# A change to a kernel

A Trainium2 kernel in raw Bass. Each change is traced through the code before it is run; then its result is given, and at the end why.

## The inputs

From the reference program:

~~~python
kernel_name = 'mk_recurrent_d1_jaxref_r8_36e326'
~~~

The reference program's inputs, by name, type and shape:

~~~text
L0_attn_x: float32 [16, 256, 128]
L0_attn_W_in: float32 [3, 128, 128]
L0_attn_b_in: float32 [3, 128]
L0_attn_params_log: float32 [3, 128]
L0_attn_W_mid: float32 [2, 128, 128]
L0_attn_b_mid: float32 [2, 128]
L0_attn_w1_w: float32 [128, 128]
L0_attn_w1_b: float32 [128]
L0_attn_w2_w: float32 [128, 128]
L0_attn_w2_b: float32 [128]
L0_attn_ln_g: float32 [128]
L0_attn_ln_b: float32 [128]
L0_ffn_W1: float32 [8, 128, 512]
L0_ffn_W2: float32 [8, 512, 128]
L0_ffn_Wg: float32 [128, 8]
L0_ffn_bg: float32 [8]
~~~

## The kernel

This version passes the check below. Parts that the changes do not touch are left out, as marked.

~~~python
from contextlib import ExitStack
import concourse.bass as bass
from concourse import mybir
P = 128
F32 = mybir.dt.float32
F32R = mybir.dt.float32r
BF16 = mybir.dt.bfloat16
I32 = mybir.dt.int32
ALU = mybir.AluOpType
ACT = mybir.ActivationFunctionType
AX_X = mybir.AxisListType.X
CH = 4
EPS = 1e-5
TWO_PI = 6.283185307179586
TWO_PI_HI = 6.28125
TWO_PI_LO = TWO_PI - TWO_PI_HI
def lru_moe(nc, x, W_small, columns, rows, W1, W2, Wg, bg, out):
    B, T, D = x.shape
    _, E, H = W1.shape
    NB = B * T // (P * CH)
    NT = NB * CH
    K = T // CH
    HALF = NB // 2
    BPH = B // 2
    COLS = BPH * K
    HC = H // P
    NTILE = NT + E - 1
    NTOK = B * T
    RW = D + 4
    RING = 4
    NBLK = 2 * CH
    EARLY = 6
    HEAD = 10
    ROUNDS = (NTILE - 2 - HEAD) // RING
    NWORD = -(-NTILE // RING)
    WCH = H
    NWCH = E * H // WCH
    UP_DMA = 4
    ACT_J = CH - 1
    WARM = 8
    XB = 4
    PAIRS = NB // 2
    assert EARLY > CH and EARLY % 4 == 2 and D == P and K * 2 == P and H == 512 and E == 8 and NB == 8 and HEAD % RING == 2
    xs_dram = nc.dram_tensor("sorted_rows", (NTILE * P, RW), F32, kind="Internal").ap()
    gate_dram = nc.dram_tensor("gate_rows", (NTOK + RING * P, D), F32, kind="Internal").ap()
    ctx = ExitStack()
    with ctx:
        def sb(name, shape, dt=F32):
            return ctx.enter_context(nc.sbuf_tensor(name, shape, dt))
        def sem(name):
            return ctx.enter_context(nc.semaphore(name))
        bank = [ctx.enter_context(nc.psum_tensor(f"bank{i}", [P, 512], F32)) for i in range(8)]
        x_sb = sb("x_sb", [P, NB, CH, D])
        xn = sb("xn", [P, NT, RW])
        x_h = sb("x_h", [P, CH, NB * P], F32R)
# ... lines 56 to 66 left out
        w1b_c, w2b_c = cols_sb[:, 8:9], cols_sb[:, 9:10]
        g_row = sb("g_row", [P, D])
        b_row = sb("b_row", [P, D])
        bg_row = sb("bg_row", [P, E])
        ident = sb("ident", [P, P])
        tri = sb("tri", [P, P], BF16)
        ones_b = sb("ones_b", [P, P], BF16)
        neg_half = sb("neg_half", [P, HALF])
        eps_c = sb("eps_c", [P, 1])
        e_minus = sb("e_minus", [P, E])
        tile_at = sb("tile_at", [P, NTILE])
        pexp = sb("pexp", [P, 3])
        mag = sb("mag", [P, 2])
        ang = sb("ang", [P, 6])
        angi = sb("angi", [P, 1], I32)
        pw = sb("pw", [P, 3, 2, CH + 1])
# ... lines 83 to 104 left out
        fmv = sb("fmv", [P, NT, 2])
        fveps = sb("fveps", [P, NT])
        fnmean = sb("fnmean", [P, NT])
        frstd = sb("frstd", [P, NT])
        fnmr = sb("fnmr", [P, NT])
# ... lines 110 to 119 left out
        token = sb("token", [P, NTILE], I32)
        rot = sb("rot", [P, 4, COLS])
        ra, rb, rc, rd = rot[:, 0, :], rot[:, 1, :], rot[:, 2, :], rot[:, 3, :]
        tabt = rot[:, 0, 0:4 * (K // 2 + 1)].rearrange("p (a b k) -> p a b k", a=2, b=2)
        ones_f = rot[:, 3, 0:E * (NT + 1)]
        carry = sb("carry", [P, 2, NB * P])
        s_sb = sb("s_sb", [P, NB, CH, D])
        fill = sb("fill", [P, RING, RW])
        v_h = sb("v_h", [P, CH, 2, D], F32R)
        v_l = sb("v_l", [P, CH, 2, D], F32R)
        xs_in = sb("xs_in", [P, RING, RW])
        xs_h = sb("xs_h", [P, 2, P], F32R)
        xs_l = sb("xs_l", [P, 2, P], F32R)
        ht = sb("ht", [P, 2, H])
        th = sb("th", [P, 2, D])
        gate = sb("gate", [P, RING, D])
        blk = sb("blk", [P, 8, COLS])
        outT, g1, yT = blk[:, 0:4, :], blk[:, 4:6, :], blk[:, 6:8, :]
        hid = blk[:, EARLY % 4:EARLY % 4 + 2, :]
        early = blk[:, :, :].rearrange("p a b -> p (a b)")
        def part(at, *shape):
            n = 1
            for d in shape:
                n *= d
            names = " ".join("abc"[:len(shape)])
            return early[:, at:at + n].rearrange(f"p ({names}) -> p {names}", **dict(zip("abc", shape)))
        tv = part(0, CH - 1, 2, D)
        tvp = part(768, CH - 1, 2, D)
        wtmp = part(1536, 2, CH, D)
        lg = part(2816, NT, E)
        posm = part(2816, E, NT)
        cand = part(3072, NT, E)
        aug = part(3328, E, NT + 1)
        base = part(3592, E, NT + 1)
        onehot = early[:, 3856:3856 + E * NT // 2].bitcast(BF16).rearrange("p (e n) -> p e n", e=E)
        tcmp = part(768, NTILE, E - 1)
        m_0 = part(0, D)[:, :]
        x_in = [sem(f"x_in{i}") for i in range(NB)]
        par_in = sem("par_in")
        win_in = sem("win_in")
        wmid_in = sem("wmid_in")
        row_in = sem("row_in")
# ... lines 162 to 167 left out
        dve_step = sem("dve_step")
        act_step = sem("act_step")
        fill_ready = sem("fill_ready")
        eps_ready = sem("eps_ready")
        filled = sem("filled")
        wgH_ready = sem("wgH_ready")
        wgL_ready = sem("wgL_ready")
# ... lines 175 to 188 left out
        bc_ready = sem("bc_ready")
# ... lines 190 to 206 left out
        tex_ready = sem("tex_ready")
# ... lines 208 to 217 left out
        ytok_ready = sem("ytok_ready")
        fstat_ready = sem("fstat_ready")
        frstd_ready = sem("frstd_ready")
        row_ready = sem("row_ready")
        sorted_out = sem("sorted_out")
# ... lines 223 to 226 left out
        up_done = sem("up_done")
        hid_ready = sem("hid_ready")
        hT_done = sem("hT_done")
        ht_ready = sem("ht_ready")
        down_done = sem("down_done")
        th_ready = sem("th_ready")
        gate_ready = sem("gate_ready")
        gate_out = [sem(f"gate_out{i}") for i in range(RING)]
        gate_ld = [sem(f"gate_ld{i}") for i in range(NB)]
        early_ready = sem("early_ready")
        sn_ready = sem("sn_ready")
        half0_ready = sem("half0_ready")
        half1_ready = sem("half1_ready")
        stored = sem("stored")
        ps_wT = bank[4]
        ps_vT = [bank[4], bank[6]]
        ps_x = [bank[0], bank[1], bank[7], bank[5]]
        ps_lg = bank[2]
        ps_rt = bank[3]
        ps_v = [[bank[4], bank[5]], [bank[6], bank[7]]]
        ps_m, ps_mb = bank[0], bank[1]
        ps_o = [bank[0], bank[1]]
        ps_1 = [bank[2], bank[3]]
        ps_2 = [bank[6], bank[7]]
        ps_y = [bank[4], bank[5]]
        ps_xs = [bank[0], bank[2]]
        ps_up = [bank[1], bank[3]]
        ps_hT = [bank[6], bank[7]]
        ps_dn = [bank[4], bank[5]]
        x_dram = x.rearrange("b t d -> (b t) d").rearrange("(g p j) d -> g p j d", p=P, j=CH)
        out_dram = out.rearrange("b t d -> (b t) d").rearrange("(g p j) d -> g p j d", p=P, j=CH)
        gate_v = gate_dram[0:NTOK, :].rearrange("(g p j) d -> g p j d", p=P, j=CH)
        gate_in = xn[:, :, 0:D].rearrange("p (g j) d -> p g j d", j=CH)
        up_dram, down_dram = W1.rearrange("d e h -> d (e h)"), W2.rearrange("p e c d -> p (e c d)")
        def bk(ap):
            return ap.rearrange("p (b k) -> p b k", k=K)
        def over_b(tab):
            return tab.unsqueeze(1).broadcast_to([P, BPH, K])
        def s_blk(b):
            hf, j = divmod(b, CH)
            return s_sb[:, hf * HALF:(hf + 1) * HALF, j, :]
        def q3(ap):
            return ap.rearrange("p (q d) -> p q d", d=D)
        block = ctx.enter_context(nc.Block())
        @block.sync
        def _(sp):
            for bb in range(NB):
                sp.dma_start(x_sb[:, bb, :, :], x_dram[bb]).then_inc(x_in[bb], 16)
                if bb == 1:
                    sp.dma_start(wg[:, :], Wg).then_inc(win_in, 16)
            sp.dma_start(w_small[:, 3:7, :], W_small[:, 3:7, :]).then_inc(wmid_in, 16)
            sp.dma_start(bg_row[:, :], bg.rearrange("(a d) -> a d", a=1).broadcast_to([P, E])).then_inc(row_in, 16)
            sp.dma_start(g_row[:, :], rows[0:1, :].broadcast_to([P, D])).then_inc(row_in, 16)
            sp.dma_start(b_row[:, :], rows[1:2, :].broadcast_to([P, D])).then_inc(row_in, 16)
            sp.wait_ge(fill_ready, 1)
            rounds = NTILE // RING
            whole = rounds * RING * P
            for u in range(RING):
                sp.dma_start(xs_dram[0:whole, :].rearrange("(i u p) c -> u p i c", u=RING, p=P)[u],
                             fill[:, u, :].unsqueeze(1).broadcast_to([P, rounds, RW])).then_inc(filled, 16)
            sp.dma_start(xs_dram[whole:NTILE * P, :].rearrange("(u p) c -> p u c", p=P),
                         fill[:, 0:NTILE - rounds * RING, :]).then_inc(filled, 16)
            for i in range(UP_DMA):
                cols = slice(i * E * H // UP_DMA, (i + 1) * E * H // UP_DMA)
                sp.dma_start(up_l[:, cols].bitcast(F32), up_dram[:, cols]).then_inc(up_in[i], 16)
            sp.dma_start(down_w[:, :], down_dram).then_inc(down_in, 16)
            sp.wait_ge(sorted_out, 16 * NT)
            def load(t, r):
                sp.dma_start(xs_in[:, r, :], xs_dram[bass.ds(t * P, P), :]).then_inc(xs_ld[r], 16)
            for t in range(RING):
                load(t, t)
            rounds = NTILE // RING - 1
            with sp.Fori(0, rounds) as i:
                for u in range(RING):
                    sp.wait_ge(xsL_ready, i * RING + u + 1)
                    load(i * RING + u + RING, u)
            for t in range((rounds + 1) * RING, NTILE):
                sp.wait_ge(xsL_ready, t - RING + 1)
                load(t, t % RING)
            for r in range(RING):
                sp.wait_ge(gate_out[r], 16 * ((NTILE - r + RING - 1) // RING))
            for bb in [*range(HALF, NB), *range(HALF)]:
                sp.dma_start(gate_in[:, bb, :, :], gate_v[bb]).then_inc(gate_ld[bb], 16)
            for bb in range(HALF):
                sp.wait_ge(half0_ready, bb + 1)
                sp.dma_start(out_dram[bb], x_sb[:, bb, :, :]).then_inc(stored, 16)
            for j in range(CH):
                sp.wait_ge(half1_ready, j + 1)
                sp.dma_start(out_dram[HALF:NB, :, j, :].rearrange("g p d -> p g d"),
                             x_sb[:, HALF:NB, j, :]).then_inc(stored, 16)
            sp.wait_ge(stored, 16 * (HALF + CH))
        @block.gpsimd
        def _(pool):
            G = nc.gpsimd
            count = [0]
            def mark(ins):
                count[0] += 1
                ins.then_inc(pool_step, 1)
            def link(ins):
                mark(ins)
                pool.wait_ge(pool_step, count[0])
            mark(G.memset(ident[:], 0.0))
            mark(G.memset(tri[:], 1.0))
            mark(G.memset(fill[:], 0.0))
            G.memset(neg_half[:], -0.5)
            mark(G.memset(pw[:, :, :, 0:1], 0.0))
            mark(G.memset(tab[:, :, 0:1], 0.0))
            G.memset(eps_c[:], EPS).then_inc(eps_ready, 1)
            for i in range(RING):
                G.memset(eights[:, i:i + 1], float(E ** i))
# ... lines 337 to 353 left out
            def normalise(bb):
                pool.wait_ge(rstd_ready, bb // 2 + 1)
                for j in range(ACT_J, CH):
                    n = bb * CH + j
                    last = G.tensor_scalar(xn[:, n, 0:D], x_sb[:, bb, j, :], mv[:, n, 0:1], rstd[:, n:n + 1],
                                           ALU.subtract, ALU.mult)
                last.then_inc(xnp_ready, 1)
# ... lines 361 to 370 left out
            def extend_pw(n):
                extend(pw, [pwt[:, i, :, 0:2 * (n + 1)].rearrange("p a (c l) -> p a c l", c=2) for i in range(2)], n)
# ... lines 373 to 409 left out
            G.tensor_tensor(bm[:], bm[:], bin_c[:, 2:3], ALU.add).then_inc(table_ready, 1)
            pool.wait_ge(filled, 16 * (RING + 1))
            pool.wait_ge(slot_ready, 1)
            for n in range(NT):
                G.indirect_dma_start(out=xs_dram, out_offset=bass.IndirectOffsetOnAxis(ap=slot[:, n:n + 1], axis=0),
                                     in_=xn[:, n, :], in_offset=None).then_inc(sorted_out, 16)
            def inverse_std(b, done):
                n = slice(b * HALF, (b + 1) * HALF)
                mark(G.tensor_scalar(fveps[:, n], fmv[:, n, 1], EPS, None, ALU.add))
                link(G.tensor_scalar(fnmean[:, n], fmv[:, n, 0], -1.0, None, ALU.mult))
                link(G.tensor_tensor(frstd[:, n], fveps[:, n], neg_half[:], ALU.pow))
                G.tensor_tensor(fnmr[:, n], fnmean[:, n], frstd[:, n], ALU.mult).then_inc(done, 1)
            def normalise_s(j):
                pool.wait_ge(frstd_ready, j + 1)
                for q in range(HALF):
                    n = j * HALF + q
                    mark(G.tensor_scalar(s_blk(j)[:, q, :], s_blk(j)[:, q, :], frstd[:, n:n + 1], fnmr[:, n:n + 1],
                                         ALU.mult, ALU.add))
            def affine(j, row, op):
                pool.wait_ge(pool_step, count[0])
                mark(G.tensor_tensor(s_blk(j), s_blk(j), row[:].unsqueeze(1).broadcast_to([P, HALF, D]), op))
            pool.wait_ge(row_ready, 2)
            for j in range(EARLY - 2):
                pool.wait_ge(fstat_ready, j + 1)
                inverse_std(j, frstd_ready)
            normalise_s(0)
            affine(0, g_row, ALU.mult)
            affine(0, b_row, ALU.add)
            for t in range(NTILE):
# ... lines 439 to 441 left out
                if t < 2:
                    pool.wait_ge(fstat_ready, EARLY - 1 + t)
                    inverse_std(EARLY - 2 + t, frstd_ready)
                j, stage_of = divmod(t + 3, 5)
                if 0 < j < EARLY:
                    if stage_of == 0:
                        normalise_s(j)
                    elif stage_of == 2:
                        affine(j, g_row, ALU.mult)
                    elif stage_of == 4 and j < EARLY - 1:
                        affine(j, b_row, ALU.add)
                    elif stage_of == 4:
                        pool.wait_ge(pool_step, count[0])
                        G.tensor_tensor(s_blk(j), s_blk(j), b_row[:].unsqueeze(1).broadcast_to([P, HALF, D]),
                                        ALU.add).then_inc(early_ready, 1)
            def combine(bb):
                pool.wait_ge(gate_ld[bb], 16)
                link(G.tensor_tensor(s_sb[:, bb, :, :], s_sb[:, bb, :, :], gate_in[:, bb, :, :], ALU.mult))
                G.tensor_tensor(x_sb[:, bb, :, :], x_sb[:, bb, :, :], s_sb[:, bb, :, :],
                                ALU.add).then_inc(half0_ready, 1)
            pool.wait_ge(pool_step, count[0])
            for bb in range(HALF):
                combine(bb)
            for k in range(EARLY, NBLK):
                pool.wait_ge(fstat_ready, k + 1)
                inverse_std(k, frstd_ready)
        @block.scalar
        def _(act):
            S = nc.scalar
            act.dma_start(cols_sb[:, :], columns).then_inc(par_in, 16)
            act.dma_start(w_small[:, 0:3, :], W_small[:, 0:3, :]).then_inc(win_in, 16)
            act.wait_ge(par_in, 16)
            S.activation(pexp[:], plog, ACT.Exp).then_inc(act_step, 1)
            act.wait_ge(act_step, 1)
            S.activation(mag[:, 0:1], pexp[:, 0:1], ACT.Exp, scale=-1.0)
            S.activation(mag[:, 1:2], pexp[:, 0:1], ACT.Exp, scale=-float(CH)).then_inc(exp_ready, 1)
            act.wait_ge(win_in, 32)
            S.copy(wg_h, wg[:]).then_inc(wgH_ready, 1)
# ... lines 480 to 483 left out
            def deviation(pair):
                act.wait_ge(stat_ready, 2 * pair + 2)
                n = slice(2 * pair * CH, 2 * (pair + 1) * CH)
                S.activation(std[:, n], mv[:, n, 1], ACT.Sqrt, bias=eps_c[:, 0:1]).then_inc(std_ready, 1)
            def normalise(bb):
                act.wait_ge(rstd_ready, bb // 2 + 1)
                for j in range(ACT_J):
                    n = bb * CH + j
                    last = S.activation(xn[:, n, 0:D], x_sb[:, bb, j, :], ACT.Identity,
                                        bias=nmr[:, n:n + 1], scale=rstd[:, n:n + 1])
                last.then_inc(xn_ready, 1)
            def upper_x(bb):
                act.wait_ge(xT_done, bb + 1)
                S.copy(x_h[:, :, bb * P:(bb + 1) * P],
                       ps_x[bb % XB][:, :].rearrange("p (j c) -> p j c", j=CH)).then_inc(xH_ready, 1)
# ... lines 499 to 511 left out
            act.wait_ge(lam_ready, 1)
            S.mul(decay[:], pw[:, 1, 1, 0:1].broadcast_to([P, COLS]), mag[:, 1:2]).then_inc(decay_ready, 1)
            act.wait_ge(row_in, 16 * 3)
            S.mul(g_row[:], g_row[:], 0.5).then_inc(row_ready, 1)
            S.mul(b_row[:], b_row[:], 0.5).then_inc(row_ready, 1)
            act.wait_ge(wmid_in, 16)
            for l in range(1, CH + 1):
# ... lines 519 to 527 left out
            S.copy(m_h[:, 1:CH, :], ps_m[:, D:CH * D]).then_inc(mH_ready, 1)
            def block_step(b, first, last):
                if b <= last:
                    act.wait_ge(o_done, b + 1)
                    if b >= 4:
                        act.wait_ge(y_ready, b - 3)
                    if b == 1:
                        act.wait_ge(tex_ready, 1)
                    S.activation(outT[:, b % 4, :], ps_o[b % 2][:, :], ACT.Identity,
                                 bias=obias[:, b % CH:b % CH + 1]).then_inc(outT_ready, 1)
                k = b - 1
                if first <= k <= last:
                    act.wait_ge(w1_done, k + 1)
                    if k >= 2:
                        act.wait_ge(w2_done, k - 1)
                    S.activation(g1[:, k % 2, :], ps_1[k % 2][:, :], ACT.Gelu,
                                 bias=w1b_c[:, 0:1]).then_inc(g1_ready, 1)
                k = b - 3
                if first <= k <= last:
                    act.wait_ge(yT_done, k + 1)
                    S.copy(s_blk(k), q3(ps_y[k % 2][:, :])).then_inc(ytok_ready, 1)
            for b in range(EARLY + 1):
                block_step(b, 0, EARLY - 1)
            def step(t, s):
                if s + 1 < NTILE:
                    act.wait_ge(xsT_done, t + 2)
                    S.copy(xs_h[:, (s + 1) % 2, :], ps_xs[(s + 1) % 2][:, 0:P]).then_inc(xsH_ready, 1)
                if s < NTILE:
                    act.wait_ge(up_done, t + 1)
                    if s >= 2:
                        act.wait_ge(hT_done, t - 1)
                    S.activation(hid[:, s % 2, :], ps_up[s % 2][:, :], ACT.Gelu_apprx_tanh).then_inc(hid_ready, 1)
                if 0 <= s - 1 < NTILE:
                    act.wait_ge(hT_done, t)
                    if s >= 3:
                        act.wait_ge(down_done, t - 2)
                    S.copy(ht[:, (s - 1) % 2, :], ps_hT[(s - 1) % 2][:, :]).then_inc(ht_ready, 1)
                if s == NTILE + 1:
                    block_step(EARLY, EARLY, NBLK - 1)
                if s >= 2:
                    act.wait_ge(down_done, t - 1)
                    S.activation(th[:, s % 2, :], ps_dn[s % 2][:, 0:D], ACT.Tanh, scale=0.5).then_inc(th_ready, 1)
            act.wait_ge(xsT_done, 1)
            S.copy(xs_h[:, 0, :], ps_xs[0][:, 0:P]).then_inc(xsH_ready, 1)
            block_step(EARLY + 1, 0, EARLY - 1)
            for t in range(HEAD):
                step(t, t)
                if t == 0:
                    block_step(EARLY + 2, 0, EARLY - 1)
            with act.Fori(0, ROUNDS) as i:
                for u in range(RING):
                    step(i * RING + HEAD + u, HEAD + u)
            for t in range(HEAD + ROUNDS * RING, NTILE + 2):
                step(t, t)
            def normalise_s(k):
                act.wait_ge(frstd_ready, k + 1)
                for q in range(HALF):
                    n = k * HALF + q
                    last = S.activation(s_blk(k)[:, q, :], s_blk(k)[:, q, :], ACT.Identity,
                                        bias=fnmr[:, n:n + 1], scale=frstd[:, n:n + 1])
                last.then_inc(sn_ready, 1)
            for b in range(EARLY + 1, NBLK + 3):
                block_step(b, EARLY, NBLK - 1)
                if EARLY <= b - 4 < NBLK - 1:
                    normalise_s(b - 4)
        @block.vector
        def _(dve):
            V = nc.vector
            count = [0]
            def mark(ins):
                count[0] += 1
                ins.then_inc(dve_step, 1)
            def settle():
                dve.wait_ge(dve_step, count[0])
            def link(ins):
                mark(ins)
                settle()
            def lower(dst, whole, upper):
                return V.tensor_tensor(dst, whole, upper.bitcast(F32), ALU.subtract)
            def stats(bb):
                dve.wait_ge(x_in[bb], 16)
                for j in range(CH):
                    mark(V.bn_stats(st[:, bb * CH + j, :], x_sb[:, bb, j, :]))
                settle()
                for j in range(CH):
                    last = V.bn_aggr(mv[:, bb * CH + j, :], st[:, bb * CH + j, :])
                last.then_inc(stat_ready, 1)
            def lower_x(bb):
                dve.wait_ge(xH_ready, bb + 1)
                lower(x_l[:, :, bb * P:(bb + 1) * P], ps_x[bb % XB][:, :].rearrange("p (j c) -> p j c", j=CH),
                      x_h[:, :, bb * P:(bb + 1) * P]).then_inc(xL_ready, 1)
            def inverse_std(pair):
                dve.wait_ge(std_ready, pair + 1)
                n = slice(2 * pair * CH, 2 * (pair + 1) * CH)
                link(V.reciprocal(rstd[:, n], std[:, n]))
                V.scalar_tensor_tensor(out=nmr[:, n], in0=mv[:, n, 0], scalar=-1.0, in1=rstd[:, n],
                                       op0=ALU.mult, op1=ALU.mult).then_inc(rstd_ready, 1)
# ... lines 625 to 676 left out
            V.tensor_tensor(onehot, pick[:].unsqueeze(1).broadcast_to([P, E, NT]),
                            e_minus[:].unsqueeze(2).broadcast_to([P, E, NT]), ALU.is_equal).then_inc(onehot_ready, 1)
            dve.wait_ge(count_done, 1)
            before = ps_rt[:, 0:E * NT].rearrange("p (e n) -> p e n", e=E)
# ... lines 681 to 692 left out
            def rotate(hf):
                vr, vi = ps_v[hf]
                br, bi = vbias[:, 0:1], vbias[:, 1:2]
                dve.wait_ge(vin_done, 2 * hf + 2)
                if hf:
                    dve.wait_ge(carry_ready, 2 * hf)
                for dst, src, b, tb in ((ra, vr, br, cosk), (rb, vi, bi, sink), (rc, vi, bi, cosk), (rd, vr, br, sink)):
                    last = V.scalar_tensor_tensor(out=bk(dst), in0=bk(src[:]), scalar=b, in1=over_b(tb),
                                                  op0=ALU.add, op1=ALU.mult)
                last.then_inc(rot_ready, 1)
            def scan(hf):
                dve.wait_ge(rot_ready, hf + 1)
                mark(V.tensor_tensor(ra, ra, rb, ALU.add))
                link(V.tensor_tensor(rc, rc, rd, ALU.subtract))
                mark(V.tensor_tensor_scan(rb, decay[:], ra, 0.0, ALU.mult, ALU.add))
                mark(V.tensor_tensor_scan(rd, decay[:], rc, 0.0, ALU.mult, ALU.add))
            def rotate_back_products(hf, c):
                tab_r, tab_i = ((cosk, sink), (sink, cosk))[c]
                settle()
                if c:
                    dve.wait_ge(carry_ready, 2 * hf + 1)
                mark(V.tensor_tensor(bk(ra), bk(rb), over_b(tab_r), ALU.mult))
                mark(V.tensor_tensor(bk(rc), bk(rd), over_b(tab_i), ALU.mult))
            def rotate_back_sum(hf, c):
                settle()
                V.tensor_tensor(bk(carry[:, c, hf * COLS:(hf + 1) * COLS])[:, :, 1:K], bk(ra)[:, :, 0:K - 1],
                                bk(rc)[:, :, 0:K - 1], (ALU.subtract, ALU.add)[c]).then_inc(carry_ready, 1)
            def rotate_back(hf, c):
                rotate_back_products(hf, c)
                rotate_back_sum(hf, c)
            dve.wait_ge(table_ready, 1)
            rotate(0)
            def carry_weights(l):
                dve.wait_ge(wtmp_ready, 1)
                V.scalar_tensor_tensor(out=b_w[:, l - 1, :], in0=wm[:, 0, :], scalar=glam[:, 1, l:l + 1],
                                       in1=wtmp[:, 0, l - 1, :], op0=ALU.mult, op1=ALU.subtract)
                V.scalar_tensor_tensor(out=c_w[:, l - 1, :], in0=wm[:, 0, :], scalar=glam[:, 0, l:l + 1],
                                       in1=wtmp[:, 1, l - 1, :], op0=ALU.mult, op1=ALU.subtract).then_inc(bc_ready, 1)
            scan(0)
            dve.wait_ge(m_done, 1)
# ... lines 733 to 745 left out
            def lower_w(c):
                cols = slice(c * WCH, (c + 1) * WCH)
                dve.wait_ge(wH_ready, c + 1)
                lower(up_l[:, cols], up_l[:, cols].bitcast(F32), up_h[:, cols]).then_inc(wL_ready, 1)
            def block_step(b, first, last):
                k = b - 2
                if first <= k <= last:
                    dve.wait_ge(w2_done, k + 1)
                    if k >= 2:
                        dve.wait_ge(yT_done, k - 1)
                    V.scalar_tensor_tensor(out=yT[:, k % 2, :], in0=ps_2[k % 2][:, :], scalar=w2b_c[:, 0:1],
                                           in1=outT[:, k % 4, :], op0=ALU.add, op1=ALU.add).then_inc(y_ready, 1)
                k = b - 3
                if first <= k <= last:
                    dve.wait_ge(ytok_ready, k + 1)
                    for q in range(HALF):
                        mark(V.bn_stats(fst[:, k * HALF + q, :], s_blk(k)[:, q, :]))
                    settle()
                    for q in range(HALF):
                        fin = V.bn_aggr(fmv[:, k * HALF + q, :], fst[:, k * HALF + q, :])
                    fin.then_inc(fstat_ready, 1)
            link(V.tensor_tensor(tcmp, tile_at[:].unsqueeze(2).broadcast_to([P, NTILE, E - 1]),
                                 base[:, 1:E, 0].unsqueeze(1).broadcast_to([P, NTILE, E - 1]), ALU.is_ge))
            dve.wait_ge(const_ready, 1)
            link(V.tensor_reduce(tex_f[:].rearrange("p m i -> p (m i)")[:, 0:NTILE], tcmp, AX_X, ALU.add))
            link(V.tensor_tensor(tex_f[:], tex_f[:], eights[:].unsqueeze(1).broadcast_to([P, NWORD + 1, RING]),
                                 ALU.mult))
            link(V.tensor_reduce(tex_r[:], tex_f[:], AX_X, ALU.add))
            V.scalar_tensor_tensor(out=tex[:], in0=tex_r[:, 1:NWORD + 1, 0], scalar=float(E ** RING),
                                   in1=tex_r[:, 0:NWORD, 0], op0=ALU.mult, op1=ALU.add).then_inc(tex_ready, 1)
            block_step(2, 0, EARLY - 1)
            rotate_back(1, 0)
            rotate_back(1, 1)
            for b in range(3, EARLY + 1):
                for c in range(4 * (b - 3), min(4 * (b - 2), NWCH)):
                    lower_w(c)
                block_step(b, 0, EARLY - 1)
            def lower_xs(t, s):
                dve.wait_ge(xsH_ready, t + 1)
                V.tensor_copy(token[:, bass.ds(t, 1)], xs_in[:, s % RING, D:D + 1].bitcast(I32))
                lower(xs_l[:, s % 2, :], ps_xs[s % 2][:, 0:P], xs_h[:, s % 2, :]).then_inc(xsL_ready, 1)
            def silu2(t, s, rnd):
                dve.wait_ge(th_ready, t + 1)
                if s >= RING:
                    dve.wait_ge(gate_out[s % RING], rnd * 16)
                V.scalar_tensor_tensor(out=gate[:, s % RING, :], in0=th[:, s % 2, :], scalar=1.0,
                                       in1=ps_dn[s % 2][:, 0:D], op0=ALU.add, op1=ALU.mult).then_inc(gate_ready, 1)
            def step(t, s, rnd):
                if s + 1 < NTILE:
                    lower_xs(t + 1, s + 1)
                if s >= 2:
                    silu2(t - 2, s - 2, rnd)
            lower_xs(0, 0)
            block_step(EARLY + 1, 0, EARLY - 1)
            for t in range(HEAD):
                step(t, t, (t - 2) // RING)
                if t == 0:
                    block_step(EARLY + 2, 0, EARLY - 1)
            with dve.Fori(0, ROUNDS) as i:
                for u in range(RING):
                    step(i * RING + HEAD + u, HEAD + u, i + (HEAD + u - 2) // RING)
            for t in range(HEAD + ROUNDS * RING, NTILE + 2):
                step(t, t, (t - 2) // RING)
            def combine(k):
                y, xk = s_blk(k), x_sb[:, HALF:NB, k - CH, :]
                mark(V.tensor_tensor(y, y, gate_in[:, HALF:NB, k - CH, :], ALU.mult))
                settle()
                V.tensor_tensor(xk, xk, y, ALU.add).then_inc(half1_ready, 1)
            def prepare(k):
                j = k - CH
                gk, xk, t = gate_in[:, HALF:NB, j, :], x_sb[:, HALF:NB, j, :], q3(rot[:, j, :])
                mark(V.tensor_tensor(t, gk, b_row[:].unsqueeze(1).broadcast_to([P, HALF, D]), ALU.mult))
                settle()
                mark(V.tensor_tensor(xk, xk, t, ALU.add))
                mark(V.tensor_tensor(gk, gk, g_row[:].unsqueeze(1).broadcast_to([P, HALF, D]), ALU.mult))
            def finish(k):
                j = k - CH
                y, xk = s_blk(k), x_sb[:, HALF:NB, j, :]
                settle()
                if k < NBLK - 1:
                    dve.wait_ge(sn_ready, k - EARLY + 1)
                    link(V.tensor_tensor(y, y, gate_in[:, HALF:NB, j, :], ALU.mult))
                    V.tensor_tensor(xk, xk, y, ALU.add).then_inc(half1_ready, 1)
                    return
                for q in range(HALF):
                    mark(V.scalar_tensor_tensor(out=y[:, q, :], in0=y[:, q, :], scalar=fmv[:, k * HALF + q, 0:1],
                                                in1=gate_in[:, HALF + q, j, :], op0=ALU.subtract, op1=ALU.mult))
                dve.wait_ge(frstd_ready, k + 1)
                settle()
                for q in range(HALF):
                    last = V.scalar_tensor_tensor(out=xk[:, q, :], in0=y[:, q, :],
                                                  scalar=frstd[:, k * HALF + q:k * HALF + q + 1],
                                                  in1=xk[:, q, :], op0=ALU.mult, op1=ALU.add)
                last.then_inc(half1_ready, 1)
            dve.wait_ge(row_ready, 2)
            block_step(EARLY + 2, EARLY, NBLK - 1)
            for bb in range(HALF, NB):
                dve.wait_ge(gate_ld[bb], 16)
            dve.wait_ge(early_ready, 1)
            for k in range(CH, EARLY):
                combine(k)
            block_step(EARLY + 3, EARLY, NBLK - 1)
            for k in range(EARLY, NBLK):
                prepare(k)
            block_step(EARLY + 4, EARLY, NBLK - 1)
            for k in range(EARLY, NBLK):
                finish(k)
        @block.tensor
        def _(pe):
            mm, tr = nc.tensor.matmul, nc.tensor.transpose
            def mm3(dst, a_h, a_l, b_h, b_l, start, stop):
                mm(dst, a_h, b_h, start=start, stop=False)
                mm(dst, a_h, b_l, start=False, stop=False)
                return mm(dst, a_l, b_h, start=False, stop=stop)
            pe.wait_ge(const_ready, 1)
            pe.wait_ge(win_in, 16 * 2)
            tr(ps_wT[:, 0:D], wi[:, 0, :], ident[:])
            tr(ps_wT[:, D:2 * D], wi[:, 1, :], ident[:]).then_inc(wT_done, 1)
            def logits(bb):
                pe.wait_ge(xL_ready, bb + 1)
                for j in range(CH):
                    n = bb * CH + j
                    tok = slice(bb * P, (bb + 1) * P)
                    dst = ps_lg[:, 2 * n * E:2 * (n + 1) * E]
                    mm(dst, x_h[:, j, tok], wg_hl[:, :], start=True, stop=False)
                    last = mm(dst[:, 0:E], x_l[:, j, tok], wg_h, start=False, stop=True)
                return last
            def busy(n):
                for _ in range(n):
                    mm(ps_rt[:, 0:P], ones_b[:], ones_b[:], start=True, stop=True)
# ... lines 876 to 896 left out
            def chunk_sums(hf, c):
                cols = slice(hf * COLS, (hf + 1) * COLS)
                for i in range(CH):
                    l = CH - 1 - i
                    last = mm3(ps_v[hf][c][:, :], v_h[:, l, c, :], v_l[:, l, c, :], x_h[:, i, cols], x_l[:, i, cols],
                               start=(i == 0), stop=(i == CH - 1))
                last.then_inc(vin_done, 1)
# ... lines 904 to 918 left out
            pe.wait_ge(mL_ready, 1)
            def block_step(b, first, last):
                if b <= last:
                    hf, j = divmod(b, CH)
                    cols = slice(hf * COLS, (hf + 1) * COLS)
                    o = ps_o[b % 2][:, :]
                    if b >= 2:
                        pe.wait_ge(outT_ready, b - 1)
                    if b == EARLY:
                        pe.wait_ge(xsL_ready, NTILE)
                    for i in range(j + 1):
                        mm3(o, m_h[:, j - i, :], m_l[:, j - i, :], x_h[:, i, cols], x_l[:, i, cols],
                            start=(i == 0), stop=False)
                    pe.wait_ge(carry_ready, 2 * hf + 2)
                    pe.wait_ge(bc_ready, j + 1)
                    mm(o, b_w[:, j, :], carry[:, 0, cols], start=False, stop=False)
                    mm(o, c_w[:, j, :], carry[:, 1, cols], start=False, stop=True).then_inc(o_done, 1)
                k = b - 1
                if first <= k <= last:
                    pe.wait_ge(outT_ready, k + 1)
                    mm(ps_1[k % 2][:, :], w1s, outT[:, k % 4, :], start=True, stop=True).then_inc(w1_done, 1)
                k = b - 2
                if first <= k <= last:
                    pe.wait_ge(g1_ready, k + 1)
                    if k == 0:
                        pe.wait_ge(rot_ready, 2)
                    if k >= 2:
                        pe.wait_ge(y_ready, k - 1)
                    mm(ps_2[k % 2][:, :], w2s, g1[:, k % 2, :], start=True, stop=True).then_inc(w2_done, 1)
                k = b - 3
                if first <= k <= last:
                    pe.wait_ge(y_ready, k + 1)
                    if k >= 2:
                        pe.wait_ge(ytok_ready, k - 1)
                    for q in range(HALF):
                        fin = tr(ps_y[k % 2][:, q * P:(q + 1) * P], yT[:, k % 2, q * P:(q + 1) * P], ident[:])
                    fin.then_inc(yT_done, 1)
            for b in range(EARLY + 1):
                block_step(b, 0, EARLY - 1)
            def transpose_x(t, s, rnd):
                r = s % RING
                pe.wait_ge(xs_ld[r], rnd * 16 + 16)
                tr(ps_xs[s % 2][:, 0:P], xs_in[:, r, 0:D], ident[:]).then_inc(xsT_done, 1)
            def experts(m):
                word = pe.value_load(tex[0:1, bass.ds(m, 1)], min_val=0, max_val=E ** 8 - 1)
                return [((word >> (3 * i)) & (E - 1)) * H for i in range(8)]
            def up(t, s, e):
                dst, a_h, a_l = ps_up[s % 2][:, :], xs_h[:, s % 2, :], xs_l[:, s % 2, :]
                pe.wait_ge(xsL_ready, t + 1)
                mm3(dst, a_h, a_l, up_h[:, bass.ds(e, H)], up_l[:, bass.ds(e, H)],
                    start=True, stop=True).then_inc(up_done, 1)
            def transpose_h(t, s):
                pe.wait_ge(hid_ready, t + 1)
                for c in range(HC):
                    last = tr(ps_hT[s % 2][:, c * P:(c + 1) * P], hid[:, s % 2, c * P:(c + 1) * P], ident[:])
                last.then_inc(hT_done, 1)
            def down(t, s, e):
                dst = ps_dn[s % 2][:, 0:D]
                pe.wait_ge(ht_ready, t + 1)
                if s >= 2:
                    pe.wait_ge(gate_ready, t - 1)
                for c in range(HC):
                    last = mm(dst, ht[:, s % 2, c * P:(c + 1) * P], down_w[:, bass.ds(e + c * D, D)],
                              start=(c == 0), stop=(c == HC - 1))
                last.then_inc(down_done, 1)
            def first_part(t, s, rnd, e):
                if s + 1 < NTILE:
                    transpose_x(t + 1, s + 1, rnd)
                if s < NTILE:
                    up(t, s, e)
                if 0 <= s - 1 < NTILE:
                    transpose_h(t - 1, s - 1)
            def steps(t0, s0, n, m, rnd_of, between=None):
                e = experts(m)
                lo = RING * ((s0 - 2) // RING) if s0 else 0
                for u in range(n):
                    s = s0 + u
                    if between:
                        between(s)
                    if s >= 2:
                        down(t0 + u - 2, s - 2, e[s - 2 - lo])
                    first_part(t0 + u + 1, s + 1, rnd_of(u), e[s + 1 - lo] if s + 1 < NTILE else None)
            def head(s):
                if s == 0:
                    block_step(EARLY + 2, 0, EARLY - 1)
                elif s == 2:
                    pe.wait_ge(down_in, 16)
                    pe.wait_ge(ytok_ready, EARLY)
            def tail(s):
                if s == NTILE + 1:
                    block_step(EARLY, EARLY, NBLK - 1)
            pe.wait_ge(outT_ready, EARLY)
            transpose_x(0, 0, 0)
            block_step(EARLY + 1, 0, EARLY - 1)
            pe.wait_ge(tex_ready, 1)
            pe.wait_ge(wL_ready, NWCH)
            pe.wait_ge(g1_ready, EARLY)
            first_part(0, 0, 0, experts(0)[0])
            steps(0, 0, 6, 0, lambda u: (u + 2) // RING, head)
            steps(6, 6, RING, 1, lambda u: (u + 8) // RING)
            with pe.Fori(0, ROUNDS) as i:
                steps(i * RING + HEAD, HEAD, RING, i + (HEAD - 2) // RING, lambda u: i + (HEAD + u + 2) // RING)
            t = HEAD + ROUNDS * RING
            steps(t, t, NTILE + 2 - t, (t - 2) // RING, lambda u: (t + u + 2) // RING, tail)
            pe.wait_ge(hid_ready, NTILE)
            pe.wait_ge(gate_ready, NTILE)
            for b in range(EARLY + 1, NBLK + 3):
                block_step(b, EARLY, NBLK - 1)
def kernel(L0_attn_x, L0_attn_W_in, L0_attn_b_in, L0_attn_params_log, L0_attn_W_mid, L0_attn_b_mid,
           L0_attn_w1_w, L0_attn_w1_b, L0_attn_w2_w, L0_attn_w2_b, L0_attn_ln_g, L0_attn_ln_b,
           L0_ffn_W1, L0_ffn_W2, L0_ffn_Wg, L0_ffn_bg):
    import numpy as np
    import concourse.bacc as bacc
    from concourse.bass_utils import run_bass_kernel_spmd
    E, H, D = L0_ffn_W2.shape
    laid_out = {
        "x": L0_attn_x,
        "w_small": np.concatenate([L0_attn_W_in, L0_attn_W_mid, L0_attn_w1_w[None], L0_attn_w2_w[None]]
                                  ).transpose(1, 0, 2),
        "columns": np.concatenate([L0_attn_params_log, L0_attn_b_in, L0_attn_b_mid, L0_attn_w1_b[None],
                                   L0_attn_w2_b[None]]).transpose(1, 0),
        "rows": np.stack([L0_attn_ln_g, L0_attn_ln_b]),
        "w1": np.asarray(L0_ffn_W1).transpose(1, 0, 2),
        "w2": np.asarray(L0_ffn_W2).reshape(E, H // P, P, D).transpose(2, 0, 1, 3),
        "wg": L0_ffn_Wg,
        "bg": L0_ffn_bg,
    }
    nc = bacc.Bacc("TRN2", target_bir_lowering=False, num_devices=1)
    arrays, args = {}, []
    for name, value in laid_out.items():
        a = np.ascontiguousarray(value)
        arrays[f"{name}_dram"] = a
        args.append(nc.dram_tensor(f"{name}_dram", a.shape, mybir.dt.from_np(a.dtype), kind="ExternalInput").ap())
    out = nc.dram_tensor("out_dram", L0_attn_x.shape, F32, kind="ExternalOutput").ap()
    lru_moe(nc, *args, out)
    r = run_bass_kernel_spmd(nc, [arrays], core_ids=[0])
    return r.results[0]["out_dram"]
~~~

## The check

Each version is built for the chip and then run in the instruction-level simulator with its race detector on. The run must end, and the outputs must be finite and agree with the reference within bounds. A version can fail by a data race, a semaphore race, a deadlock, NaN or inf, wrong values, a read of memory that it has not written, or a refusal by the build. The simulator fills memory that was never written with NaN and refuses most reads of bytes that still belong to an earlier tile.

## Change 1, to the kernel above

~~~diff
--- before.py
+++ after.py
@@ -29,7 +29,7 @@
     RW = D + 4
     RING = 4
     NBLK = 2 * CH
-    EARLY = 6
+    EARLY = NBLK - 1
     HEAD = 10
     ROUNDS = (NTILE - 2 - HEAD) // RING
     NWORD = -(-NTILE // RING)
@@ -40,7 +40,7 @@
     WARM = 8
     XB = 4
     PAIRS = NB // 2
-    assert EARLY > CH and EARLY % 4 == 2 and D == P and K * 2 == P and H == 512 and E == 8 and NB == 8 and HEAD % RING == 2
+    assert D == P and K * 2 == P and H == 512 and E == 8 and NB == 8 and HEAD % RING == 2
     xs_dram = nc.dram_tensor("sorted_rows", (NTILE * P, RW), F32, kind="Internal").ap()
     gate_dram = nc.dram_tensor("gate_rows", (NTOK + RING * P, D), F32, kind="Internal").ap()
     ctx = ExitStack()
@@ -73,6 +73,7 @@
         ones_b = sb("ones_b", [P, P], BF16)
         neg_half = sb("neg_half", [P, HALF])
         eps_c = sb("eps_c", [P, 1])
+        unread = sb("unread", [P, 1])
         e_minus = sb("e_minus", [P, E])
         tile_at = sb("tile_at", [P, NTILE])
         pexp = sb("pexp", [P, 3])
@@ -135,7 +136,7 @@
         gate = sb("gate", [P, RING, D])
         blk = sb("blk", [P, 8, COLS])
         outT, g1, yT = blk[:, 0:4, :], blk[:, 4:6, :], blk[:, 6:8, :]
-        hid = blk[:, EARLY % 4:EARLY % 4 + 2, :]
+        hid = [blk[:, (EARLY + i) % 4, :] for i in range(2)]
         early = blk[:, :, :].rearrange("p a b -> p (a b)")
         def part(at, *shape):
             n = 1
@@ -152,7 +153,7 @@
         aug = part(3328, E, NT + 1)
         base = part(3592, E, NT + 1)
         onehot = early[:, 3856:3856 + E * NT // 2].bitcast(BF16).rearrange("p (e n) -> p e n", e=E)
-        tcmp = part(768, NTILE, E - 1)
+        tcmp = fill[:, :, :].rearrange("p u c -> p (u c)")[:, 0:NTILE * (E - 1)].rearrange("p (t e) -> p t e", e=E - 1)
         m_0 = part(0, D)[:, :]
         x_in = [sem(f"x_in{i}") for i in range(NB)]
         par_in = sem("par_in")
@@ -234,7 +235,6 @@
         gate_out = [sem(f"gate_out{i}") for i in range(RING)]
         gate_ld = [sem(f"gate_ld{i}") for i in range(NB)]
         early_ready = sem("early_ready")
-        sn_ready = sem("sn_ready")
         half0_ready = sem("half0_ready")
         half1_ready = sem("half1_ready")
         stored = sem("stored")
@@ -249,10 +249,11 @@
         ps_1 = [bank[2], bank[3]]
         ps_2 = [bank[6], bank[7]]
         ps_y = [bank[4], bank[5]]
-        ps_xs = [bank[0], bank[2]]
-        ps_up = [bank[1], bank[3]]
-        ps_hT = [bank[6], bank[7]]
-        ps_dn = [bank[4], bank[5]]
+        par = EARLY % 2
+        ps_xs = [bank[par], bank[2 + par]]
+        ps_up = [bank[1 - par], bank[3 - par]]
+        ps_hT = [bank[6 + par], bank[7 - par]]
+        ps_dn = [bank[4 + par], bank[5 - par]]
         x_dram = x.rearrange("b t d -> (b t) d").rearrange("(g p j) d -> g p j d", p=P, j=CH)
         out_dram = out.rearrange("b t d -> (b t) d").rearrange("(g p j) d -> g p j d", p=P, j=CH)
         gate_v = gate_dram[0:NTOK, :].rearrange("(g p j) d -> g p j d", p=P, j=CH)
@@ -305,7 +306,7 @@
                 load(t, t % RING)
             for r in range(RING):
                 sp.wait_ge(gate_out[r], 16 * ((NTILE - r + RING - 1) // RING))
-            for bb in [*range(HALF, NB), *range(HALF)]:
+            for bb in [0, *range(HALF, NB), *range(1, HALF)]:
                 sp.dma_start(gate_in[:, bb, :, :], gate_v[bb]).then_inc(gate_ld[bb], 16)
             for bb in range(HALF):
                 sp.wait_ge(half0_ready, bb + 1)
@@ -460,11 +461,12 @@
                 G.tensor_tensor(x_sb[:, bb, :, :], x_sb[:, bb, :, :], s_sb[:, bb, :, :],
                                 ALU.add).then_inc(half0_ready, 1)
             pool.wait_ge(pool_step, count[0])
-            for bb in range(HALF):
-                combine(bb)
+            combine(0)
             for k in range(EARLY, NBLK):
                 pool.wait_ge(fstat_ready, k + 1)
                 inverse_std(k, frstd_ready)
+            for bb in range(1, HALF):
+                combine(bb)
         @block.scalar
         def _(act):
             S = nc.scalar
@@ -531,13 +533,13 @@
                     act.wait_ge(o_done, b + 1)
                     if b >= 4:
                         act.wait_ge(y_ready, b - 3)
-                    if b == 1:
-                        act.wait_ge(tex_ready, 1)
                     S.activation(outT[:, b % 4, :], ps_o[b % 2][:, :], ACT.Identity,
                                  bias=obias[:, b % CH:b % CH + 1]).then_inc(outT_ready, 1)
                 k = b - 1
                 if first <= k <= last:
                     act.wait_ge(w1_done, k + 1)
+                    if k == 0:
+                        act.wait_ge(bc_ready, CH)
                     if k >= 2:
                         act.wait_ge(w2_done, k - 1)
                     S.activation(g1[:, k % 2, :], ps_1[k % 2][:, :], ACT.Gelu,
@@ -548,6 +550,9 @@
                     S.copy(s_blk(k), q3(ps_y[k % 2][:, :])).then_inc(ytok_ready, 1)
             for b in range(EARLY + 1):
                 block_step(b, 0, EARLY - 1)
+            def load_table(func):
+                S.activation(unread[:], eps_c[:], func)
+            load_table(ACT.Gelu_apprx_tanh)
             def step(t, s):
                 if s + 1 < NTILE:
                     act.wait_ge(xsT_done, t + 2)
@@ -556,14 +561,12 @@
                     act.wait_ge(up_done, t + 1)
                     if s >= 2:
                         act.wait_ge(hT_done, t - 1)
-                    S.activation(hid[:, s % 2, :], ps_up[s % 2][:, :], ACT.Gelu_apprx_tanh).then_inc(hid_ready, 1)
+                    S.activation(hid[s % 2], ps_up[s % 2][:, :], ACT.Gelu_apprx_tanh).then_inc(hid_ready, 1)
                 if 0 <= s - 1 < NTILE:
                     act.wait_ge(hT_done, t)
                     if s >= 3:
                         act.wait_ge(down_done, t - 2)
                     S.copy(ht[:, (s - 1) % 2, :], ps_hT[(s - 1) % 2][:, :]).then_inc(ht_ready, 1)
-                if s == NTILE + 1:
-                    block_step(EARLY, EARLY, NBLK - 1)
                 if s >= 2:
                     act.wait_ge(down_done, t - 1)
                     S.activation(th[:, s % 2, :], ps_dn[s % 2][:, 0:D], ACT.Tanh, scale=0.5).then_inc(th_ready, 1)
@@ -579,17 +582,9 @@
                     step(i * RING + HEAD + u, HEAD + u)
             for t in range(HEAD + ROUNDS * RING, NTILE + 2):
                 step(t, t)
-            def normalise_s(k):
-                act.wait_ge(frstd_ready, k + 1)
-                for q in range(HALF):
-                    n = k * HALF + q
-                    last = S.activation(s_blk(k)[:, q, :], s_blk(k)[:, q, :], ACT.Identity,
-                                        bias=fnmr[:, n:n + 1], scale=frstd[:, n:n + 1])
-                last.then_inc(sn_ready, 1)
-            for b in range(EARLY + 1, NBLK + 3):
+            load_table(ACT.Gelu)
+            for b in range(EARLY, NBLK + 3):
                 block_step(b, EARLY, NBLK - 1)
-                if EARLY <= b - 4 < NBLK - 1:
-                    normalise_s(b - 4)
         @block.vector
         def _(dve):
             V = nc.vector
@@ -764,6 +759,7 @@
                     for q in range(HALF):
                         fin = V.bn_aggr(fmv[:, k * HALF + q, :], fst[:, k * HALF + q, :])
                     fin.then_inc(fstat_ready, 1)
+            dve.wait_ge(filled, 16 * (RING + 1))
             link(V.tensor_tensor(tcmp, tile_at[:].unsqueeze(2).broadcast_to([P, NTILE, E - 1]),
                                  base[:, 1:E, 0].unsqueeze(1).broadcast_to([P, NTILE, E - 1]), ALU.is_ge))
             dve.wait_ge(const_ready, 1)
@@ -806,50 +802,32 @@
                     step(i * RING + HEAD + u, HEAD + u, i + (HEAD + u - 2) // RING)
             for t in range(HEAD + ROUNDS * RING, NTILE + 2):
                 step(t, t, (t - 2) // RING)
-            def combine(k):
-                y, xk = s_blk(k), x_sb[:, HALF:NB, k - CH, :]
-                mark(V.tensor_tensor(y, y, gate_in[:, HALF:NB, k - CH, :], ALU.mult))
-                settle()
-                V.tensor_tensor(xk, xk, y, ALU.add).then_inc(half1_ready, 1)
-            def prepare(k):
-                j = k - CH
-                gk, xk, t = gate_in[:, HALF:NB, j, :], x_sb[:, HALF:NB, j, :], q3(rot[:, j, :])
-                mark(V.tensor_tensor(t, gk, b_row[:].unsqueeze(1).broadcast_to([P, HALF, D]), ALU.mult))
-                settle()
-                mark(V.tensor_tensor(xk, xk, t, ALU.add))
-                mark(V.tensor_tensor(gk, gk, g_row[:].unsqueeze(1).broadcast_to([P, HALF, D]), ALU.mult))
             def finish(k):
-                j = k - CH
-                y, xk = s_blk(k), x_sb[:, HALF:NB, j, :]
-                settle()
-                if k < NBLK - 1:
-                    dve.wait_ge(sn_ready, k - EARLY + 1)
-                    link(V.tensor_tensor(y, y, gate_in[:, HALF:NB, j, :], ALU.mult))
-                    V.tensor_tensor(xk, xk, y, ALU.add).then_inc(half1_ready, 1)
-                    return
+                y = s_blk(k)
+                dve.wait_ge(fstat_ready, k + 1)
                 for q in range(HALF):
                     mark(V.scalar_tensor_tensor(out=y[:, q, :], in0=y[:, q, :], scalar=fmv[:, k * HALF + q, 0:1],
-                                                in1=gate_in[:, HALF + q, j, :], op0=ALU.subtract, op1=ALU.mult))
+                                                in1=g_row[:], op0=ALU.subtract, op1=ALU.mult))
                 dve.wait_ge(frstd_ready, k + 1)
                 settle()
                 for q in range(HALF):
-                    last = V.scalar_tensor_tensor(out=xk[:, q, :], in0=y[:, q, :],
-                                                  scalar=frstd[:, k * HALF + q:k * HALF + q + 1],
-                                                  in1=xk[:, q, :], op0=ALU.mult, op1=ALU.add)
-                last.then_inc(half1_ready, 1)
+                    mark(V.scalar_tensor_tensor(out=y[:, q, :], in0=y[:, q, :],
+                                                scalar=frstd[:, k * HALF + q:k * HALF + q + 1],
+                                                in1=b_row[:], op0=ALU.mult, op1=ALU.add))
+            def combine(k):
+                y, xk = s_blk(k), x_sb[:, HALF:NB, k - CH, :]
+                link(V.tensor_tensor(y, y, gate_in[:, HALF:NB, k - CH, :], ALU.mult))
+                V.tensor_tensor(xk, xk, y, ALU.add).then_inc(half1_ready, 1)
             dve.wait_ge(row_ready, 2)
-            block_step(EARLY + 2, EARLY, NBLK - 1)
+            for b in range(EARLY + 2, NBLK + 3):
+                block_step(b, EARLY, NBLK - 1)
+            for k in range(EARLY, NBLK):
+                finish(k)
             for bb in range(HALF, NB):
                 dve.wait_ge(gate_ld[bb], 16)
             dve.wait_ge(early_ready, 1)
-            for k in range(CH, EARLY):
+            for k in range(CH, NBLK):
                 combine(k)
-            block_step(EARLY + 3, EARLY, NBLK - 1)
-            for k in range(EARLY, NBLK):
-                prepare(k)
-            block_step(EARLY + 4, EARLY, NBLK - 1)
-            for k in range(EARLY, NBLK):
-                finish(k)
         @block.tensor
         def _(pe):
             mm, tr = nc.tensor.matmul, nc.tensor.transpose
@@ -970,7 +948,7 @@
             def transpose_h(t, s):
                 pe.wait_ge(hid_ready, t + 1)
                 for c in range(HC):
-                    last = tr(ps_hT[s % 2][:, c * P:(c + 1) * P], hid[:, s % 2, c * P:(c + 1) * P], ident[:])
+                    last = tr(ps_hT[s % 2][:, c * P:(c + 1) * P], hid[s % 2][:, c * P:(c + 1) * P], ident[:])
                 last.then_inc(hT_done, 1)
             def down(t, s, e):
                 dst = ps_dn[s % 2][:, 0:D]
@@ -1004,9 +982,6 @@
                 elif s == 2:
                     pe.wait_ge(down_in, 16)
                     pe.wait_ge(ytok_ready, EARLY)
-            def tail(s):
-                if s == NTILE + 1:
-                    block_step(EARLY, EARLY, NBLK - 1)
             pe.wait_ge(outT_ready, EARLY)
             transpose_x(0, 0, 0)
             block_step(EARLY + 1, 0, EARLY - 1)
@@ -1019,10 +994,10 @@
             with pe.Fori(0, ROUNDS) as i:
                 steps(i * RING + HEAD, HEAD, RING, i + (HEAD - 2) // RING, lambda u: i + (HEAD + u + 2) // RING)
             t = HEAD + ROUNDS * RING
-            steps(t, t, NTILE + 2 - t, (t - 2) // RING, lambda u: (t + u + 2) // RING, tail)
+            steps(t, t, NTILE + 2 - t, (t - 2) // RING, lambda u: (t + u + 2) // RING)
             pe.wait_ge(hid_ready, NTILE)
             pe.wait_ge(gate_ready, NTILE)
-            for b in range(EARLY + 1, NBLK + 3):
+            for b in range(EARLY, NBLK + 3):
                 block_step(b, EARLY, NBLK - 1)
 def kernel(L0_attn_x, L0_attn_W_in, L0_attn_b_in, L0_attn_params_log, L0_attn_W_mid, L0_attn_b_mid,
            L0_attn_w1_w, L0_attn_w1_b, L0_attn_w2_w, L0_attn_w2_b, L0_attn_ln_g, L0_attn_ln_b,
~~~

### Trace

1. Hunks in order.
- `EARLY` goes 6 → 7, and the assert loses its `EARLY` terms.
- New `unread` [P,1].
- `hid` becomes a list of two `blk` slots.
- `tcmp` moves from `blk` to `fill`.
- `sn_ready` is gone.
- `par` permutes `ps_xs/ps_up/ps_hT/ps_dn`.
- SP loads gate group 0 first.
- Pool: `combine(0)`, then `inverse_std(7)`, then `combine(1..3)`.
- ACT: the `tex_ready` wait goes, `bc_ready >= CH` is added at k=0, `load_table` is added twice, and late block 7 runs after all steps.
- DVE: waits `filled`; `prepare` is removed; `finish` and `combine` are rewritten.
- PE: `tail` is removed and the late loop starts at 7.

2. Sizes. NB=8 gives B*T=4096. K=64 gives T=256, B=16, COLS=512. NT=32, NTILE=39, RW=132, ROUNDS=27//4=6, NWCH=8. Early blocks are 0..6; the late block is 7 alone.

3. `hid` slots. (7+0)%4=3 and (7+1)%4=0, so `hid[0]` is outT slot 3 (block 3) and `hid[1]` is slot 0 (block 4). Can ACT write `hid[1]` while block 4 is still read? ACT's `block_step(7)` has k=4 and waits `yT_done >= 5`. PE raised that after `y_ready >= 5`, and y(4) is the last reader of outT block 4. This precedes every `hid` write. Blocks 5 and 6 sit in slots 1 and 2, untouched. Block 7 returns to slot 3. ACT writes it after `o_done >= 8`, which comes after PE's last transpose of `hid[0]` (s=38); ACT also waited `hT_done` 39.

4. Banks with par=1: xs=[1,3], up=[0,2], hT=[7,6], dn=[5,4]. Last early users are o5→1, o6→0, w1(5)→3, w1(6)→2, w2(5)→7, w2(6)→6, yT(5)→5, yT(6)→4.
- `transpose_x(0)` writes bank 1 after `outT_ready >= 7`: o5 has been read.
- `transpose_x(1)` writes bank 3, and up(0) writes bank 0, after `g1_ready >= 7`.
- up(1) writes bank 2 after the same wait.
- `transpose_h(0)` writes bank 7. y(5) must be read, and yT(5) in `block_step(8)` waited `y_ready >= 6`.
- `transpose_h(1)` writes bank 6. yT(6) in `head(0)` waited `y_ready >= 7`.
- down(0) writes bank 5 and down(1) bank 4, after `ytok_ready >= 7`.

Every first write has its wait. A middle trip keeps the two-way alternation, since only the names are permuted.

5. Back to block 7. PE waits `hid_ready` 39 and `gate_ready` 39. o(7) goes to bank 1 = xs[0] after `xsL_ready >= 39`. w1(7) goes to bank 3 = xs[1], also covered. w2(7) goes to bank 7 = hT[0]; ACT's last read is `ht_ready` 39, waited in down(38). yT(7) goes to bank 5 = dn[0], both readers done by `gate_ready` 39. No collision is left.

6. Does moving block 7 deadlock? `gate_ready` 39 needs th(38) in ACT step 40, which no longer contains a block step. ACT then takes b=7..10: `o_done` 8, `w1_done` 8, `w2_done` 6, `yT_done` 8. DVE takes b=9,10: `w2_done` 8, `yT_done` 6, `ytok_ready` 8. Each count matches eight increments. In the early part, DVE does lower_xs(0), `block_step(8)`, lower_xs(1), `block_step(9)`. PE's yT(6) sits in `head(0)` after up(0), and ACT copies it after hid(0). The orders agree.

7. Removed `tex_ready` wait on ACT. What did it protect? The old `tcmp` at 768..1040 lay under outT[1] and outT[2]; it has left. Also under `blk`:
- `tv`/`tvp` (0..1535): outT[1] waits `o_done >= 2`, hence `carry_ready >= 2`, hence the chunk sums that take `v_h`/`v_l`. The lines that compute these are left out.
- `wtmp` (1536..2559): under outT[3] and g1[0]. The g1[0] write at b=1 now waits `bc_ready >= 4`, and outT[3] comes later in ACT order. `carry_weights` orders both its reads before its increment, by DVE's in-order queue.
- `lg`/`posm` at 2816: under g1[1], written at b=2 after `bc_ready` 4. Printed routing lines precede `rotate(0)`; left-out lines are not judged.
- `base` (3592..3855) is read by `tcmp`. It lies under yT[1], which only DVE writes, later, after the link.

8. Did the removed wait protect bank 3 (`ps_rt`) from w1(1)? `outT_ready >= 2` implies `carry_ready >= 2`, after DVE's read of `before` ahead of `rotate(0)`. Bank 6 (`ps_v[1][0]`) keeps `rot_ready >= 2`. `bc_ready` 4 cannot deadlock: ACT used to wait at the same block for the later `tex_ready`.

9. `tcmp` in `fill`: 39*7=273 elements of 4*132=528. The five DMAs that read `fill` each add 16, so `filled >= 80` means all have landed. Full counts are what the Trainium skill requires under "DMA: Bandwidth & Descriptors". The Pool memset precedes them through `fill_ready`. Could DVE's wait hang? DVE already passed `table_ready`; Pool itself waits `filled` on the next line, so whatever raises `fill_ready` on Pool lies before it. No later line reads `fill`.

10. Pool indices. Five `inverse_std` calls (0..4) wait fstat 1..5; t=0,1 wait fstat 6 and 7 for blocks 5 and 6. DVE raises 7 in `block_step(9)` before any gate, so there is no cycle. `divmod(t+3,5)` gives j=6 at t=27, 29, 31, all below 39; `early_ready` comes at t=31. `combine(0)` follows the `pool_step` wait and `gate_ld[0]`. `inverse_std(7)` waits fstat 8, which DVE raises without Pool's help, and gives `frstd_ready` 8. Order on `half0_ready` is still bb=0..3, as SP stores.

11. `finish(7)`: `fstat_ready >= 8` covers the unmarked `bn_aggr`. It computes (y-mean)*g, then `frstd_ready` 8 and `settle`, then *rstd + b. The halved rows were waited by `row_ready` 2. This equals the early blocks' formula. `combine(4)` begins with a multiply that does not touch block 7, and its `link` settles all of finish's marks, so `combine(7)` reads finished data. Blocks 4..6 are covered by `early_ready`, issued after Pool's full `pool_step` wait. Removing `prepare` moves g and b into y, so x + gate*(…) is the same sum. `half1_ready` reaches 4.

12. `load_table`: is `eps_c` written? The same engine reads it in `deviation`; the matching wait is left out. `unread` has no reader, and its two writes are far apart on one strict-FIFO engine, with waits between. The first load follows the last early Gelu, g1(6) at b=7. SBUF to SBUF [P,1] is a legal ACTIVATE. Growth is one column, so no sum is needed.

13. The gate reload into `xn` still follows every `gate_out` wait and `sorted_out`. Group 0 first changes only which `gate_ld` fires.

14. Forecast: no fault found. The riskiest new accesses are ACT's g1[0]/outT[3] writes over `wtmp` without `tex_ready`, closed by `act.wait_ge(bc_ready, CH)`, and `tcmp` over `fill`, closed by `dve.wait_ge(filled, 16 * (RING + 1))`. The remaining doubt lies in the left-out routing and carry lines.

Verdict before the run: it passes the check (chance of passing: 85 in 100).

### Result

The version passed the check.

## Why change 1 passed

A near version failed with a data race:

~~~text
RaceCondition: Single-core race (core 0)
READ(fmv) without proper synchronization with prior op WRITE(fmv) which is DVE instruction #354, but this READ is only synchronized with DVE instructions through #353.
Prior Instruction I-1596 : DVE BNStatsAggregate wait:S[dve_step]>=110 out=[dt.float32@fmv_set+56:[[64, 128], [1, 2]]] in=[dt.float32@fst_set+168:[[192, 128], [1, 6]]] 
[cut]
~~~

From that version to this one:

~~~diff
--- before.py
+++ after.py
@@ -805,4 +805,5 @@
             def finish(k):
                 y = s_blk(k)
+                dve.wait_ge(fstat_ready, k + 1)
                 for q in range(HALF):
                     mark(V.scalar_tensor_tensor(out=y[:, q, :], in0=y[:, q, :], scalar=fmv[:, k * HALF + q, 0:1],
~~~

`finish(7)` is where this could most easily break. Its first instructions take `fmv[:, k * HALF + q, 0:1]` as a scalar right after `block_step(10, ...)`, whose four `bn_aggr` writes carry no `dve_step` increment. Only the last increments a semaphore, through `fin.then_inc(fstat_ready, 1)`. The line that keeps it right is `dve.wait_ge(fstat_ready, k + 1)`: at k=7 it waits for 8, which only block 7's last `bn_aggr` can bring.

The near version lacks that line. Its message names `fmv_set+56`, element 28*2, and `fst_set+168`, 28*6: the first `bn_aggr` of block 7. That writer's own `dve_step>=110` wait covers the `bn_stats` before it, so the read was synchronized only through #353 while the write is #354.

In the kernel before the change `finish(6)` ran first. Its `link(...)` waited on a DVE instruction issued after those `bn_aggr` writes, and so covered them. With `EARLY` at 7, `finish(7)` stands alone.

The rule comes from the message. The Trainium skill, under "VectorE: DVE Perf Modes", agrees that DRAIN does not make a same-engine read-after-write safe, but measured that one intervening DVE op removes the stale read. Here three instructions lie between each write and its read, so harm on a chip is unclear (not run).

The trace in hindsight. The forecast was right. Step 11 decided it: "`fstat_ready >= 8` covers the unmarked `bn_aggr`" is exactly the point at which the near version failed. Step 14 ranked the `wtmp` and `tcmp` overlays as riskiest; the near run shows that the `fmv` read also hung on one line. Steps 7, 8, 9 and 12 rest partly on left-out lines: the routing reads, the `fill_ready` increment and the wait behind `eps_c`. The pass settles those doubts for the simulator.

To carry over. When a change removes or moves instructions between an unmarked DVE write and a DVE read of it, check that an explicit drain or a wait still orders the read: a wait on an increment from that write or from a later DVE compute instruction, directly or through another engine that had waited for one; a `settle()` counts only the marked ones.
